# A change to a kernel

A Trainium2 kernel in raw Bass. Each change is traced through the code before it is run; then its result is given, and at the end why.

## The inputs

From the reference program:

~~~python
kernel_name = 'mk_xattn_ffn_d1_seqx_r4_1bff6b'
~~~

The reference program's inputs, by name, type and shape:

~~~text
x: float32 [4, 512, 512]
ctx_2048: float32 [4, 512, 512]
L0_xattn_Wq: float32 [512, 512]
L0_xattn_Wk: float32 [512, 512]
L0_xattn_Wv: float32 [512, 512]
L0_ffn_Wr: float32 [512, 7]
L0_ffn_br: float32 [7]
L0_ffn_gate_bias: float32 [7]
L0_ffn_Wup: float32 [7, 512, 512]
L0_ffn_bup: float32 [7, 512]
L0_ffn_Wgate: float32 [7, 512, 512]
L0_ffn_bgate: float32 [7, 512]
L0_ffn_Wdown: float32 [7, 512, 512]
L0_ffn_bdown: float32 [7, 512]
L0_ffn_Wsu: float32 [512, 512]
L0_ffn_bsu: float32 [512]
L0_ffn_Wsg: float32 [512, 512]
L0_ffn_bsg: float32 [512]
L0_ffn_Wsd: float32 [512, 512]
L0_ffn_bsd: float32 [512]
~~~

## The kernel

This version passes the check below. Parts that the changes do not touch are left out, as marked.

~~~python
from contextlib import ExitStack
import concourse.bass as bass
from concourse import mybir
FP32 = mybir.dt.float32
FP32R = mybir.dt.float32r
ALU = mybir.AluOpType
ACT = mybir.ActivationFunctionType
AX = mybir.AxisListType
P = 128
def moe_layer(nc, x, ctx_t, wq_t, wk_t, wv_t, w_all, b_up_gate, b_down, w_router, b_router, gate_bias, xn_dram,
              y_dram, out):
    TOKENS, D = x.shape
    BATCH = ctx_t.shape[0]
    SEQ = TOKENS // BATCH
    CTX = ctx_t.shape[3]
    DC = D // P
    HD = 16
    TILES = TOKENS // P
    BT = SEQ // P
    MT = CTX // P
    GROUPS = D // P
    HEADS = D // HD
    QUADS = 4
    UNITS = BATCH * GROUPS
    STEPS = 2 * MT
    ER = w_router.shape[2]
    LN_EPS, RMS_EPS = 1e-5, 1e-6
    EARLY = 2
    with ExitStack() as ctx:
        att = ExitStack()
        def sem(name):
            return ctx.enter_context(nc.semaphore(name))
        def sb(name, shape, dt=FP32):
            return ctx.enter_context(nc.sbuf_tensor(name, shape, dt))
        def asb(name, shape, dt=FP32):
            return att.enter_context(nc.sbuf_tensor(name, shape, dt))
        def ps(name, shape):
            return att.enter_context(nc.psum_tensor(name, shape, FP32))
# ... lines 39 to 44 left out
        raw_loaded = [sem(f"raw_loaded{m}") for m in range(3)]
# ... lines 46 to 52 left out
        mv2 = sb("mv2", [P, BT, 2])
        wq_hi, wq_lo = (asb(n, [P, GROUPS, DC, P], FP32R) for n in ("wq_hi", "wq_lo"))
        wk_hi, wk_lo = (asb(n, [P, GROUPS, DC, P], FP32R) for n in ("wk_hi", "wk_lo"))
        wv_hi, wv_lo = (asb(n, [P, DC, D], FP32R) for n in ("wv_hi", "wv_lo"))
        ctx_hi, ctx_lo = (asb(n, [P, DC, CTX], FP32R) for n in ("ctx_hi", "ctx_lo"))
        mv = asb("mv", [P, BT, 2])
        with ExitStack() as shared:
            q_raw, k_raw = (shared.enter_context(nc.sbuf_tensor(n, [P, EARLY, DC, P], FP32)) for n in ("q_raw", "k_raw"))
            v_raw = shared.enter_context(nc.sbuf_tensor("v_raw", [P, DC, D], FP32))
        probs = asb("probs", [P, 2, QUADS, SEQ])
        with ExitStack() as shared:
            q_raw2, k_raw2 = (shared.enter_context(nc.sbuf_tensor(n, [P, GROUPS - EARLY, DC, P], FP32))
                              for n in ("q_raw2", "k_raw2"))
# ... lines 66 to 80 stand in the diff
        bank_a, bank_b = ps("bank_a", [P, 512]), ps("bank_b", [P, 512])
        tr = ps("tr", [P, 512])
        x_first = [sem(f"x_first{t}") for t in range(BT)]
        x_rest, r_loaded = sem("x_rest"), sem("r_loaded")
        w_loaded = {n: sem(f"w_loaded_{n}") for n in ("k0", "q0", "v", "k1", "q1", "k2", "q2")}
        ctx_loaded, ctx_high, ctx_split = sem("ctx_loaded"), sem("ctx_high"), sem("ctx_split")
        w_high, w_split = sem("w_high"), sem("w_split")
        n2_ready, n2_stored = sem("n2_ready"), [sem("n2_stored0"), sem("n2_stored1")]
        ident_zero, ident_set, blocks_set, masks_set = (
            sem(n) for n in ("ident_zero", "ident_set", "blocks_set", "masks_set"))
        ones_set, zeros_set, y_filled = sem("ones_set"), sem("zeros_set"), sem("y_filled")
        power_set, mean_ready, rsqrt_ready = sem("power_set"), sem("mean_ready"), sem("rsqrt_ready")
        xn_ready, first_t, xt_high, xt_split = (sem(n) for n in ("xn_ready", "first_t", "xt_high", "xt_split"))
        first_v, v_ready = sem("first_v"), sem("v_ready")
        a_ready, a_free = sem("a_ready"), sem("a_free")
        b_ready, b_free = sem("b_ready"), sem("b_free")
        tr_ready, tr_free = sem("tr_ready"), sem("tr_free")
        sqq_done, sqk_done = sem("sqq_done"), sem("sqk_done")
        ssq_ready, ssk_ready = sem("ssq_ready"), sem("ssk_ready")
        rq_ready, rk_ready = sem("rq_ready"), sem("rk_ready")
# ... lines 101 to 106 stand in the diff
        def bcast(v, n):
            return v.rearrange("(a n) -> a n", a=1).to_broadcast([P, n])
        W_AT = {w: n for n, w in enumerate(("k0", "q0", "v", "q1", "k1", "q2", "k2", "q3", "k3"))}
        def batch_of(u):
            b, g = divmod(u, GROUPS)
            return b, g, b + 1 < BATCH, b >= 1
        def uses(bank):
            order = {"a": [("k", 0), ("k", 1)], "b": [("q", 0), ("q", 1), ("v", 0, 2)],
                     "tr": [("sum_k", 0), ("sum_q", 0), ("sum_q", 1)]}[bank]
            for u in range(UNITS):
                b, g, more, behind = batch_of(u)
                ahead = u + 2 < UNITS
                if bank == "a":
                    order += [("v", b + 1, 2 * g - 3)] * (more and g >= 2) + [("t", b + 1, 0)] * (more and g == 1)
                    order += [("k", u + 2)] * ahead
                elif bank == "b":
# ... lines 123 to 130 stand in the diff
                    order += [("gates", b - 1, 0)] * (behind and g == 2) + [("sum_q", u + 2)] * ahead
            if bank == "tr":
# ... lines 133 to 138 stand in the diff
        def _(pool):
            nc.gpsimd.memset(ident[:], 0.0).then_inc(ident_zero, 1)
            nc.gpsimd.memset(power[:], -0.5).then_inc(power_set, 1)
            pool.wait_ge(ident_zero, 1)
            nc.gpsimd.affine_select(out=ident[:], in_=ident[:], compare_op=ALU.not_equal, fill=1.0, base=0,
                                    pattern=[[-1, P]], channel_multiplier=1).then_inc(ident_set, 1)
            pool.wait_ge(power_set, 1)
            def root(n, half):
                pool.wait_ge(mean_ready, n + 1)
                nc.gpsimd.tensor_tensor(rsqrt[:, half], mean_sq[:, half], power[:], ALU.pow).then_inc(rsqrt_ready, 1)
            nc.gpsimd.memset(blocks[:], 1.0).then_inc(blocks_set, 1)
            pool.wait_ge(blocks_set, 1)
            at = blocks[:].rearrange("p (a n) -> p a n", n=HD)
            nc.gpsimd.affine_select(out=at, in_=at, compare_op=ALU.is_ge, fill=0.0, base=0,
                                    pattern=[[-HD, P // HD], [0, HD]], channel_multiplier=1).then_inc(blocks_set, 1)
            pool.wait_ge(blocks_set, 2)
# ... lines 155 to 170 stand in the diff
            def load_context(b):
                sp.dma_start(ctx_raw[:], ctx_t[b]).then_inc(ctx_loaded, 16)
            for t in range(BT):
                sp.dma_start(x_sb[:, t, :], x_v[:, t, :]).then_inc(x_first[t], 16)
            sp.dma_start(k_raw[:, 0], wk_t[:, 0]).then_inc(w_loaded["k0"], 16)
# ... lines 176 to 185 left out
            sp.dma_start(x_sb[:, BT:, :], x_v[:, BT:, :]).then_inc(x_rest, 16)
# ... lines 187 to 192 left out
            for b in range(1, BATCH):
# ... lines 194 to 196 left out
                else:
                    sp.dma_start(w_raw[:, 2], w_all[0, :, 2]).then_inc(raw_loaded[2], 16)
                    sp.wait_ge(b_ready, B_AT["q", UNITS - 1] + 1)
# ... lines 200 to 207 left out
            for par in range(2):
                sp.wait_ge(n2_stored[par], 16 * (TILES - BT) // 2)
        @block.tensor
        def _(pe):
            used = {"a": 0, "b": 0, "tr": 0}
            def begin(bank, at, use, free):
                assert at[use] == used[bank], (bank, use)
                used[bank] += 1
                if at[use]:
                    pe.wait_ge(free, at[use])
            def scored(u, s):
# ... lines 219 to 226 left out
                for part in (k_hi, k_lo):
                    for j in range(QUADS):
                        rows = slice(32 * j, 32 * j + 32)
                        last = nc.tensor.matmul(scores[:, j, :], part[rows, u % 2, ab, mt * P:(mt + 1) * P],
                                                q_st[rows, u % 2, ab, :], start=(part is k_hi), stop=(part is k_lo),
                                                skip_group_check=True)
                last.then_inc(sc_ready, 1)
            def weighed(t):
# ... lines 235 to 239 left out
                if g == 0 and ab == 0:
                    pe.wait_ge(v_ready, b * MT + mt + 1 + (t == 2))
                    pe.wait_ge(ones_set, min(b + 1, 2))
                for j in range(QUADS):
                    head = g * (P // HD) + 2 * j + ab
                    last = nc.tensor.matmul(o_ps[32 * j:32 * j + HD + 1, :], v_sb[b % 2][:, mt, head, :],
                                            probs[:, t % 2, j, :], start=(mt == 0), stop=(mt == MT - 1),
                                            skip_group_check=True)
                last.then_inc(pv_done, 1)
            def three(at, stat, mov, first, last):
                for a, b in ((0, 0), (0, 1), (1, 0)):
# ... lines 251 to 278 stand in the diff
                pe.wait_ge(ctx_split, b * MT + mt + 1)
                keys = slice(mt * P, (mt + 1) * P)
                for c in range(DC):
# ... lines 282 to 295 stand in the diff
                for t in range(BT):
                    last = nc.tensor.transpose(tr[:, t * P:(t + 1) * P], o_sb[:, t * P:(t + 1) * P], ident[:])
                last.then_inc(tr_ready, 1)
            def four_transposes(at, src):
# ... lines 300 to 302 left out
            def norm_transposes(b, i):
                if i:
                    begin("tr", TR_AT, ("t", b, i), tr_free)
                    at, ready = tr, tr_ready
                else:
                    begin("a", A_AT, ("t", b, i), a_free)
                    at, ready = bank_a, a_ready
                pe.wait_ge(xn_ready, tile_of(b, i) + 1)
                four_transposes(at, xn[:, i % 2, :]).then_inc(ready, 1)
            def norm2_transposes(b, i):
                begin("tr", TR_AT, ("l", b, i), tr_free)
                pe.wait_ge(n2_ready, tile_of(b, i) + 1)
                four_transposes(tr, xn[:, 2 + i % 2, :]).then_inc(tr_ready, 1)
            def gates(b, i):
                begin("tr", TR_AT, ("gates", b, i), tr_free)
                pe.wait_ge(tr_free, TR_AT["l", b, i + 1] + 1)
                for t in range(2):
                    for c in range(DC):
                        last = nc.tensor.matmul(tr[:, t * ER:(t + 1) * ER], xt2[:, t, c, :], wr[:, c, :],
                                                start=(c == 0), stop=(c == DC - 1), skip_group_check=True)
                last.then_inc(tr_ready, 1)
# ... lines 324 to 399 stand in the diff
                    scored(u, s)
# ... lines 401 to 406 stand in the diff
        @block.scalar
        def _(act):
            def high(name, dst, src, g):
                act.wait_ge(w_loaded[name], 16)
# ... lines 411 to 414 left out
            def norm_high(b, i):
                if i:
                    act.wait_ge(tr_ready, TR_AT["t", b, i] + 1)
                    xt_high_out(tr[:], i)
                else:
                    act.wait_ge(b_ready, B_AT["q", b * GROUPS - 1] + 1)
                    act.wait_ge(a_ready, A_AT["t", b, i] + 1)
# ... lines 422 to 437 stand in the diff
                act.wait_ge(a_free, A_AT["k", max(u - 1, 0)] + 1)
                act.wait_ge(r2k_ready, max(u, 1))
                nc.scalar.activation(r0[:], ssq[:], ACT.Ln).then_inc(act_step, 1)
            def log_k(u):
                act.wait_ge(ssk_ready, u + 1)
                if u:
                    act.wait_ge(b_free, B_AT["q", u] + 1)
                    act.wait_ge(r2q_ready, u + 1)
                nc.scalar.activation(r0[:], ssk[:], ACT.Ln).then_inc(act_step, 1)
# ... lines 447 to 449 left out
                act.wait_ge(act_step, steps[0])
            def root_q(u):
                logged()
                nc.scalar.activation(r0[:], r0[:], ACT.Exp, scale=-0.5).then_inc(rq_ready, 1)
# ... lines 454 to 468 stand in the diff
                if n:
                    act.wait_ge(tr_ready, TR_AT["out", (n - 1) // 2, (n - 1) % 2] + 1)
                nc.scalar.copy(o_sb[:], o_ps[:]).then_inc(o_evac, 1)
            def before_exp(u, s):
                b, g, more, behind = batch_of(u)
                nxt = u + 1 < UNITS
                if s == 0:
                    if nxt:
                        log_q(u + 1)
                elif s == 1:
                    if u:
                        group_out(u - 1, 1)
                    if nxt:
                        root_q(u + 1)
                elif s == 2:
# ... lines 484 to 508 stand in the diff
                act.wait_ge(first_v, n)
                nc.scalar.copy(v_sb[0][:, mt, :, 0:HD], scores[:, mt, :].rearrange("p (h d) -> p h d", d=HD))\
                  .then_inc(v_ready, 1)
            nc.scalar.preload_act_table_set("natural_log_exp_and_others")
            high("k0", wk_hi[:, 0], k_raw[:, 0], 0)
            act.wait_ge(ctx_loaded, 16)
            for mt in range(MT):
                keys = slice(mt * P, (mt + 1) * P)
                nc.scalar.activation(ctx_hi[:, :, keys], ctx_raw[:, :, keys], ACT.Copy).then_inc(ctx_high, 1)
            high("q0", wq_hi[:, 0], q_raw[:, 0], 0)
            for i in range(BT):
                act.wait_ge(first_t, i + 1)
                xt_high_out(scores[:, i, :], i)
            square_k(0)
# ... lines 523 to 536 stand in the diff
            for u in range(UNITS):
                for s in range(STEPS):
                    t = STEPS * u + s
                    before_exp(u, s)
# ... lines 541 to 544 left out
            group_out(UNITS - 1, 1)
        @block.vector
        def _(dve):
# ... lines 548 to 554 left out
            def take_tr(use):
                assert TR_AT[use] == taken[0], use
                taken[0] += 1
                dve.wait_ge(tr_ready, TR_AT[use] + 1)
            def stat(tile, to):
                done(nc.vector.bn_stats(stats[:], x_sb[:, tile, :]))
                done(nc.vector.bn_aggr(to, stats[:]))
            def ask_roots(of, half):
                nc.vector.tensor_scalar(mean_sq[:, half], of[:, :, 1], LN_EPS, None, ALU.add).then_inc(mean_ready, 1)
            def weight_low(name, lo, raw, hi, wait=True):
# ... lines 565 to 568 left out
                nc.vector.tensor_tensor(lo, raw, hi.bitcast(FP32), ALU.subtract).then_inc(w_split, 1)
# ... lines 570 to 573 left out
            def context_low(mt):
                keys = slice(mt * P, (mt + 1) * P)
                nc.vector.tensor_tensor(ctx_lo[:, :, keys], ctx_raw[:, :, keys], ctx_hi[:, :, keys].bitcast(FP32),
                                        ALU.subtract).then_inc(ctx_split, 1)
            def context_split(b, mt):
                if mt == 0:
                    dve.wait_ge(ctx_loaded, 16 * (b + 1))
                    dve.wait_ge(a_ready, A_AT["k", b * GROUPS - 1] + 1)
# ... lines 582 to 586 left out
            def norm(b, i):
                if i == 0:
                    dve.wait_ge(rsqrt_ready, (1, 2, 3, 5)[b])
                elif i == 2:
                    dve.wait_ge(a_ready, A_AT["t", b, 0] + 1)
                elif i == 3:
                    dve.wait_ge(tr_ready, TR_AT["t", b, 1] + 1)
                normed(xn[:, i % 2, :], tile_of(b, i), mv[:, i, 0:1], rsqrt[:, 0, i:i + 1]).then_inc(xn_ready, 1)
            def norm2(b, i):
# ... lines 596 to 599 left out
                normed(xn[:, 2 + i % 2, :], tile_of(b, i), mv2[:, i, 0:1], rsqrt[:, 1, i:i + 1]).then_inc(n2_ready, 1)
            def columns(i, src):
                return slice(i * P, (i + 1) * P), src.rearrange("p (c n) -> p c n", c=DC)
            def xt_low(src, i, high):
                dve.wait_ge(xt_high, high)
# ... lines 605 to 611 stand in the diff
                    dve.sem_inc(tr_free)
                else:
                    dve.wait_ge(a_ready, A_AT["t", b, i] + 1)
                    done(xt_low(bank_a[:], i, high))
                    dve.sem_inc(a_free)
                dve.sem_inc(xt_split)
            def norm_both(b, i):
                take_tr(("t", b, i))
                cols, src = columns(i, tr[:])
                done(nc.vector.tensor_copy(xt_hi[:, :, cols], src))
                done(nc.vector.tensor_tensor(xt_lo[:, :, cols], src, xt_hi[:, :, cols].bitcast(FP32), ALU.subtract))
                dve.sem_inc(tr_free)
                dve.sem_inc(xt_split)
            def norm2_out(b, i):
# ... lines 626 to 628 left out
                nc.vector.tensor_copy(xt2[:, i % 2], tr[:].rearrange("p (c n) -> p c n", c=DC)).then_inc(tr_free, 1)
            def gates_out(b, i):
                take_tr(("gates", b, i))
                t = tile_of(b, i)
                nc.vector.tensor_tensor(gate[:, t:t + 2, :], tr[:, 0:2 * ER].rearrange("p (t e) -> p t e", e=ER),
                                        brt[:].unsqueeze(1).to_broadcast([P, 2, ER]), ALU.add).then_inc(tr_free, 1)
            def v_out(b, mt):
                if mt % 2:
                    dve.wait_ge(a_ready, A_AT["v", b, mt] + 1)
                    src, free = bank_a, a_free
                else:
                    dve.wait_ge(b_ready, B_AT["v", b, mt] + 1)
# ... lines 641 to 644 left out
            def sums_q(u):
                take_tr(("sum_q", u))
                done(nc.vector.tensor_scalar(ssq[:], tr[:], HD * RMS_EPS, None, ALU.add))
                dve.sem_inc(tr_free)
                dve.sem_inc(ssq_ready)
            def sums_k(u):
                take_tr(("sum_k", u))
                done(nc.vector.tensor_scalar(ssk[:], tr[:], HD * RMS_EPS, None, ALU.add))
                dve.sem_inc(tr_free)
                dve.sem_inc(ssk_ready)
            def first_root_q(u):
                dve.wait_ge(rq_ready, u + 1)
                nc.vector.tensor_tensor(qn[:], bank_b[:], r0[:], ALU.mult).then_inc(b_free, 1)
            def first_root_k(u):
                dve.wait_ge(rk_ready, u + 1)
                nc.vector.tensor_tensor(kn[:], bank_a[:], r0[:], ALU.mult).then_inc(a_free, 1)
            def newton(at, sums):
                done(nc.vector.tensor_tensor(r2[:], sums[:], r2[:], ALU.mult))
                nc.vector.scalar_tensor_tensor(at[:], r2[:], -3.0, at[:], ALU.add, ALU.mult).then_inc(norm_done, 1)
            def newton_q(u):
                dve.wait_ge(r2q_ready, u + 1)
                dve.wait_ge(b_free, B_AT["q", u] + 1)
                newton(qn, ssq)
                dve.wait_ge(norm_done, 2 * u + 1 if u else 2)
            def newton_k(u):
                dve.wait_ge(r2k_ready, u + 1)
                dve.wait_ge(a_free, A_AT["k", u] + 1)
                newton(kn, ssk)
                dve.wait_ge(norm_done, 2 * u + 2 if u else 1)
# ... lines 674 to 677 left out
            def stack_q(u, ab):
# ... lines 679 to 681 left out
                nc.vector.scalar_tensor_tensor(q_st[:, u % 2, ab, :], twin[:], lower[:, 0:1], twin_hi[:].bitcast(FP32),
                                               ALU.mult, ALU.subtract).then_inc(q_stacked, 1)
            def stack_k(u, ab):
                twin_read(k_stacked)
                done(nc.vector.stream_shuffle(twin[:], kn[:], (UPPER_TWICE, LOWER_TWICE)[ab]))
                hi = k_hi[:, u % 2, ab, :]
                done(nc.vector.tensor_scalar(hi, twin[:], sign[:, 0:1], None, ALU.mult))
                nc.vector.scalar_tensor_tensor(k_lo[:, u % 2, ab, :], twin[:], sign[:, 0:1], hi.bitcast(FP32),
                                               ALU.mult, ALU.subtract).then_inc(k_stacked, 1)
            def finalize(u, ab):
# ... lines 692 to 697 left out
                dve.sem_inc(tr_free)
# ... lines 699 to 701 left out
            def step(u, s):
                b, g, more, behind = batch_of(u)
                nxt = u + 1 < UNITS
                coming = 1 if u == 0 else b + 2 if g == GROUPS - 1 else BATCH
                def stat1(i):
                    if coming < BATCH:
                        if u == 0 and i == 0:
                            dve.wait_ge(x_rest, 16)
                        stat(tile_of(coming, i), mv[:, i, :])
# ... lines 711 to 716 left out
                elif s == 1:
# ... lines 718 to 721 left out
                    if behind and g == 2:
                        norm2(b - 1, 1)
                    if behind and g == 3:
                        norm2_out(b - 1, 2)
                    if u < 2:
                        for n, hi, lo, raw in (("q", wq_hi, wq_lo, q_raw2), ("k", wk_hi, wk_lo, k_raw2)):
                            weight_split(f"{n}{u + EARLY}", hi[:, u + EARLY], lo[:, u + EARLY], raw[:, u])
                    if nxt:
                        first_root_q(u + 1)
                elif s == 2:
                    if more and g == 2:
# ... lines 733 to 740 stand in the diff
                        v_out(b + 1, 2 * g - 4)
                    if more and g == 2:
# ... lines 743 to 751 stand in the diff
                elif s == 4:
                    if behind and g == 2:
                        norm2_out(b - 1, 0)
# ... lines 755 to 802 stand in the diff
                        norm2(b - 1, 0)
                    if behind and g == 2:
                        norm2(b - 1, 3)
            for t in range(BT):
                dve.wait_ge(x_first[t], 16)
                stat(t, mv[:, t, :])
            ask_roots(mv, 0)
            nc.vector.memset(o_ps[:], 0.0).then_inc(masks_set, 1)
            dve.wait_ge(blocks_set, 3)
            done(nc.vector.tensor_reduce(lower[:], blocks[:].rearrange("p (j n) -> p j n", n=32)[:, :, HD],
# ... lines 813 to 819 left out
            for i in range(BT):
                normed(xn[:, i, :], i, mv[:, i, 0:1], rsqrt[:, 0, i:i + 1]).then_inc(xn_ready, 1)
# ... lines 822 to 843 left out
        TS = 2 * P
# ... lines 845 to 848 left out
        COLS = 2 * (MOST + NB)
        PART = (2 * TILES + 2 * NB) // 2
        RUNS = [(0, PART), (PART, 2 * TILES), (2 * TILES + 2 * NA, 3 * TILES)]
# ... lines 852 to 865 left out
        order, top = sb("order", [P, ER]), sb("top", [P, TILES])
        prob = sb("prob", [P, 2, TILES])
        before = sb("before", [P, P])
# ... lines 869 to 884 left out
        def two_banks(name):
            return ctx.enter_context(nc.psum_tensor(name, [P, 2, 2, TS], FP32))
        xt_ps, u_ps, z_ps, y_ps = two_banks("xt_ps"), two_banks("u_ps"), two_banks("z_ps"), two_banks("y_ps")
        y_v = y_ps[:].rearrange("p j a n -> p j (a n)")
        b_loaded = [sem("b_loaded0"), sem("b_loaded1")]
        var_ready, rstd_ready, gates_read = sem("var_ready"), sem("rstd_ready"), sem("gates_read")
        t2_ready, t2_done, gate_part, sel_ready, exp_ready = (
            sem(n) for n in ("t2_ready", "t2_done", "gate_part", "sel_ready", "exp_ready"))
# ... lines 893 to 907 left out
        def routed(engine, head, tile, first_tile=None):
# ... lines 909 to 912 left out
            def expert(j, par, nth, first, end):
                head(j, par, nth, first + NA)
                if first_tile is not None:
                    first_tile(j, first + NA, par)
                    first = first + 1
# ... lines 918 to 1014 left out
        def _(pe):
            def norm_transposes(t):
                pe.wait_ge(n2_ready, TILES - BT + t + 1)
                if t >= 2:
                    pe.wait_ge(t2_done, t - 1)
                else:
                    pe.wait_ge(xl_done, t + 1)
                bank = xt_ps[:, t % 2].rearrange("p a n -> p (a n)")
                for c in range(DC):
                    last = nc.tensor.transpose(bank[:, c * P:(c + 1) * P], y_sb[:, t % 2, c * P:(c + 1) * P], ident[:])
                last.then_inc(t2_ready, 1)
            def gates(t):
                pe.wait_ge(t2_done, t + 1)
                place = (s_sb, g_sb)[t % 2]
                at = z_ps[:, 0].rearrange("p a n -> p (a n)")[:, t * ER:(t + 1) * ER]
                for c in range(DC):
                    last = nc.tensor.matmul(at, place[:, c, 0:P], wr[:, c, :], start=(c == 0), stop=(c == DC - 1))
                last.then_inc(gate_part, 1)
            def three(out_ps, stat, mov, first, last):
                for a, b in ((0, 0), (0, 1), (1, 0)):
                    ins = nc.tensor.matmul(out_ps, stat[a], mov[b], start=(first and a + b == 0),
                                           stop=(last and a == 1), skip_group_check=True)
                return ins
# ... lines 1038 to 1049 left out
            def prefixes():
# ... lines 1051 to 1055 left out
                for t in range(TILES):
                    behind = [P, TILES - t, ER]
# ... lines 1058 to 1200 left out
        def _(dve):
# ... lines 1202 to 1232 left out
            def last_gates():
# ... lines 1234 to 1244 left out
                gates = z_ps[:, 0].rearrange("p a n -> p (a n)")[:, 0:BT * ER].rearrange("p (t e) -> p t e", e=ER)
# ... lines 1246 to 1304 left out
            def run_of(i):
                begin, end = RUNS[i]
# ... lines 1307 to 1313 left out
            def hot_cols(i):
# ... lines 1315 to 1322 left out
                last = nc.vector.tensor_tensor(hot_col[:, at, :], hot_col[:, at, :],
# ... lines 1324 to 1326 left out
            def table_out(w):
                dve.wait_ge(window_ready, w + 2)
                part = xt_ps[:, 0].rearrange("p a n -> p (a n)")[:, 0:COLS]
# ... lines 1330 to 1453 left out
~~~

## The check

Each version is built for the chip and then run in the instruction-level simulator with its race detector on. The run must end, and the outputs must be finite and agree with the reference within bounds. A version can fail by a data race, a semaphore race, a deadlock, NaN or inf, wrong values, a read of memory that it has not written, or a refusal by the build. The simulator fills memory that was never written with NaN and refuses most reads of bytes that still belong to an earlier tile. The race detector takes semaphore waits and drains, with what follows from them, as order. Queue order serves between TensorE's matmuls and transposes, except in the row-tile case below; on another engine it does not order a compute instruction's write after an earlier compute instruction's read, whatever the distance. It also counts as data races, when nothing orders them, two engines on one PSUM bank and 32-partition quadrant, reads included; two matmuls from different row tiles of one tiling mode into one bank and quadrant; and two Pool instructions in which different Q7 cores both read or both write the same 16 partitions, the cores being counted from each operand's start partition. A wait on an engine's compute instruction covers its earlier compute instructions. Most reads of SBUF or PSUM bytes last written under another tensor's name are refused, padding included.

## Change 1, to the kernel above

~~~diff
--- before.py
+++ after.py
@@ -66,15 +66,20 @@
         v_sb = [asb("v_sb1", [P, MT, HEADS, HD + 1]), asb("v_sb0", [P, MT, HEADS, HD + 1])][::-1]
         q_st = asb("q_st", [P, 2, 2, SEQ], FP32R)
         k_hi, k_lo = (asb(n, [P, 2, 2, CTX], FP32R) for n in ("k_hi", "k_lo"))
-        sq, ssq, ssk, r0, r2 = (asb(n, [P, SEQ]) for n in ("sq", "ssq", "ssk", "r0", "r2"))
+        with ExitStack() as shared:
+            sq = shared.enter_context(nc.sbuf_tensor("sq", [P, SEQ], FP32))
+        sq_lo = asb("sq_lo", [P, SEQ], FP32R)
+        ssq, ssk, r0, r2 = (asb(n, [P, SEQ]) for n in ("ssq", "ssk", "r0", "r2"))
         qn, kn, twin = (asb(n, [P, SEQ]) for n in ("qn", "kn", "twin"))
-        twin_hi = asb("twin_hi", [P, SEQ], FP32R)
+        twin_hi, sq_hi = (asb(n, [P, SEQ], FP32R) for n in ("twin_hi", "sq_hi"))
         xn = asb("xn", [P, 4, D])
         xt2 = asb("xt2", [P, 2, DC, P])
+        with ExitStack() as shared:
+            blocks = shared.enter_context(nc.sbuf_tensor("blocks", [P, P], FP32))
         o_sb = asb("o_sb", [P, SEQ])
         o_n = asb("o_n", [P, BT, QUADS, HD])
         rec = asb("rec", [P, BT, QUADS])
-        blocks = asb("blocks", [P, P])
+        blocks_r = asb("blocks_r", [P, P], FP32R)
         lower, sign = asb("lower", [P, 1]), asb("sign", [P, 1])
         scores = ps("scores", [P, QUADS, SEQ])
         o_ps = ps("o_ps", [P, SEQ])
@@ -101,6 +106,7 @@
         r2q_ready, r2k_ready = sem("r2q_ready"), sem("r2k_ready")
         norm_done, q_stacked, k_stacked = sem("norm_done"), sem("q_stacked"), sem("k_stacked")
         sc_ready, p_ready, pv_done, o_evac = (sem(n) for n in ("sc_ready", "p_ready", "pv_done", "o_evac"))
+        sq_high, sq_split = sem("sq_high"), sem("sq_split")
         dve_step, act_step = sem("dve_step"), sem("act_step")
         passed = sem("passed")
         block = att.enter_context(nc.Block())
@@ -123,8 +129,8 @@
                     order += [("v", b + 1, 2 * g - 4)] * (more and g >= 2) + [("q", u + 2)] * ahead
                 else:
                     order += [("t", b + 1, 2)] * (more and g == 2) + [("l", b - 1, 2)] * (behind and g == 3)
-                    order += [("out", u - 1, 1)] * (u > 0)
-                    order += [("sum_k", u + 1)] * (u + 1 < UNITS) + [("t", b + 1, 3)] * (more and g == 2)
+                    order += [("out", u - 1, 1)] * (u > 0) + [("t", b + 1, 3)] * (more and g == 2)
+                    order += [("sum_k", u + 1)] * (u + 1 < UNITS)
                     order += [("l", b - 1, 0), ("l", b - 1, 1)] * (behind and g == 2)
                     order += [("l", b - 1, 3), ("gates", b - 1, 2)] * (behind and g == 3)
                     order += [("out", u, 0)] + [("t", b + 1, 1)] * (more and g == 1)
@@ -133,6 +139,13 @@
                 order.append(("out", UNITS - 1, 1))
             return {use: n for n, use in enumerate(order)}
         A_AT, B_AT, TR_AT = uses("a"), uses("b"), uses("tr")
+        SUMS = [("sum_k", 0), ("sum_q", 0), ("sum_q", 1)]
+        for u in range(UNITS):
+            SUMS += [("sum_k", u + 1)] * (u + 1 < UNITS) + [("sum_q", u + 2)] * (u + 2 < UNITS)
+        SUM_AT = {use: n for n, use in enumerate(SUMS)}
+        K_TURNS = {6: (0, 4), 7: (4, 6), 0: (6, 10), 1: (10, 12)}
+        Q_TURNS = {2: (0, 4), 3: (4, 6), 4: (6, 10), 5: (10, 12)}
+        Q_TURNS_V = {3: (0, 4), 4: (4, 9), 5: (9, 12)}
         def tile_of(b, i):
             return b * BT + i
         @block.gpsimd
@@ -155,16 +168,51 @@
             nc.gpsimd.affine_select(out=at, in_=at, compare_op=ALU.is_ge, fill=0.0, base=HD - 1,
                                     pattern=[[HD, P // HD], [0, HD]], channel_multiplier=-1).then_inc(blocks_set, 1)
             nc.gpsimd.memset(v_sb[0][:, :, :, HD:], 1.0).then_inc(ones_set, 1)
+            pool.wait_ge(blocks_set, 3)
+            nc.gpsimd.tensor_copy(blocks_r[:], blocks[:]).then_inc(blocks_set, 1)
+            def square_parts(use):
+                n = SUM_AT[use]
+                pool.wait_ge(sqk_done if use[0] == "sum_k" else sqq_done, use[1] + 1)
+                if n:
+                    pool.wait_ge(tr_ready, TR_AT[SUMS[n - 1]] + 1)
+                nc.gpsimd.tensor_copy(sq_hi[:], sq[:]).then_inc(sq_high, 1)
+                pool.wait_ge(sq_high, n + 1)
+                nc.gpsimd.tensor_tensor(sq_lo[:], sq[:], sq_hi[:].bitcast(FP32), ALU.subtract).then_inc(sq_split, 1)
+            def root2_q(u):
+                pool.wait_ge(rq_ready, u + 1)
+                pool.wait_ge(norm_done, 2 * u if u else 1)
+                nc.gpsimd.tensor_tensor(r2[:], r0[:], r0[:], ALU.mult).then_inc(r2q_ready, 1)
+            def root2_k(u):
+                pool.wait_ge(rk_ready, u + 1)
+                if u:
+                    pool.wait_ge(norm_done, 2 * u + 1)
+                nc.gpsimd.tensor_tensor(r2[:], r0[:], r0[:], ALU.mult).then_inc(r2k_ready, 1)
             root(0, 0)
             nc.gpsimd.memset(xt2[:, 1], 0.0).then_inc(zeros_set, 1)
-            root(1, 0)
-            pool.wait_ge(w_split, len(W_AT))
-            nc.gpsimd.memset(v_sb[1][:, :, :, HD:], 1.0).then_inc(ones_set, 1)
-            root(2, 0)
-            root(3, 1)
-            root(4, 0)
-            root(5, 1)
-            root(6, 1)
+            square_parts(("sum_k", 0))
+            root2_k(0)
+            square_parts(("sum_q", 0))
+            root2_q(0)
+            square_parts(("sum_q", 1))
+            roots = 1
+            for u in range(UNITS):
+                b, g, more, behind = batch_of(u)
+                if u + 1 < UNITS:
+                    root2_q(u + 1)
+                    square_parts(("sum_k", u + 1))
+                if behind and g == 1:
+                    root(roots, 1)
+                    roots += 1
+                if u + 1 < UNITS:
+                    root2_k(u + 1)
+                if u + 2 < UNITS:
+                    square_parts(("sum_q", u + 2))
+                if u == 1:
+                    pool.wait_ge(w_split, len(W_AT))
+                    nc.gpsimd.memset(v_sb[1][:, :, :, HD:], 1.0).then_inc(ones_set, 1)
+                if u == 0 or (g == GROUPS - 1 and b + 2 < BATCH):
+                    root(roots, 0)
+                    roots += 1
         @block.sync
         def _(sp):
             x_v = x.rearrange("(t p) d -> p t d", p=P)
@@ -251,28 +299,30 @@
                     ins = nc.tensor.matmul(at, stat[a], mov[b], start=(first and a + b == 0), stop=(last and a == 1),
                                            skip_group_check=True)
                 return ins
-            def q_passes(u, part):
+            TURNS = [(c, a, b) for c in range(DC) for a, b in ((0, 0), (0, 1), (1, 0))]
+            def q_turns(u, first, end):
                 g = u % GROUPS
-                if part == 0:
+                if first == 0:
                     begin("b", B_AT, ("q", u), b_free)
                     pe.wait_ge(w_split, W_AT[f"q{g}"] + 1)
                     pe.wait_ge(xt_split, (u // GROUPS + 1) * BT)
-                turns = [(c, a, b) for c in range(DC) for a, b in ((0, 0), (0, 1), (1, 0))]
-                for c, a, b in turns[4 * part:4 * part + 4]:
+                for c, a, b in TURNS[first:end]:
                     last = nc.tensor.matmul(bank_b[:], (wq_hi, wq_lo)[a][:, g, c, :], (xt_hi, xt_lo)[b][:, c, :],
                                             start=(c == 0 and a + b == 0), stop=(c == DC - 1 and a == 1),
                                             skip_group_check=True)
-                if part == 2:
+                if end == len(TURNS):
                     last.then_inc(b_ready, 1)
-            def k_chunk(u, c):
+            def k_turns(u, first, end):
                 g = u % GROUPS
-                if c == 0:
+                if first == 0:
                     begin("a", A_AT, ("k", u), a_free)
                     pe.wait_ge(w_split, W_AT[f"k{g}"] + 1)
                     pe.wait_ge(ctx_split, (u // GROUPS + 1) * MT)
-                last = three(bank_a[:], (wk_hi[:, g, c, :], wk_lo[:, g, c, :]), (ctx_hi[:, c, :], ctx_lo[:, c, :]),
-                             c == 0, c == DC - 1)
-                if c == DC - 1:
+                for c, a, b in TURNS[first:end]:
+                    last = nc.tensor.matmul(bank_a[:], (wk_hi, wk_lo)[a][:, g, c, :], (ctx_hi, ctx_lo)[b][:, c, :],
+                                            start=(c == 0 and a + b == 0), stop=(c == DC - 1 and a == 1),
+                                            skip_group_check=True)
+                if end == len(TURNS):
                     last.then_inc(a_ready, 1)
             def v_all(at, b, mt):
                 pe.wait_ge(w_split, W_AT["v"] + 1)
@@ -282,14 +332,12 @@
                     last = three(at, (ctx_hi[:, c, keys], ctx_lo[:, c, keys]), (wv_hi[:, c, :], wv_lo[:, c, :]),
                                  c == 0, c == DC - 1)
                 return last
-            def sum_q(u):
-                begin("tr", TR_AT, ("sum_q", u), tr_free)
-                pe.wait_ge(sqq_done, u + 1)
-                nc.tensor.matmul(tr[:], blocks[:], sq[:], start=True, stop=True).then_inc(tr_ready, 1)
-            def sum_k(u):
-                begin("tr", TR_AT, ("sum_k", u), tr_free)
-                pe.wait_ge(sqk_done, u + 1)
-                nc.tensor.matmul(tr[:], blocks[:], sq[:], start=True, stop=True).then_inc(tr_ready, 1)
+            def sum_up(use):
+                begin("tr", TR_AT, use, tr_free)
+                pe.wait_ge(sq_split, SUM_AT[use] + 1)
+                nc.tensor.matmul(tr[:], blocks_r[:], sq_hi[:], start=True, stop=False, skip_group_check=True)
+                nc.tensor.matmul(tr[:], blocks_r[:], sq_lo[:], start=False, stop=True, skip_group_check=True)\
+                  .then_inc(tr_ready, 1)
             def out_transposes(u, ab):
                 begin("tr", TR_AT, ("out", u, ab), tr_free)
                 pe.wait_ge(o_evac, 2 * u + ab + 1)
@@ -324,76 +372,72 @@
             def between(u, s):
                 b, g, more, behind = batch_of(u)
                 ahead = u + 2 < UNITS
+                early_v = u == 0 or (more and g >= 2)
+                if s in (0, 1) and u + 1 < UNITS:
+                    k_turns(u + 1, *K_TURNS[s])
                 if s == 0:
-                    if u + 1 < UNITS:
-                        k_chunk(u + 1, 2)
                     if more and g == 2:
                         norm_transposes(b + 1, 2)
                     if behind and g == 3:
                         norm2_transposes(b - 1, 2)
-                elif s == 1:
-                    if u + 1 < UNITS:
-                        k_chunk(u + 1, 3)
-                    if u:
-                        out_transposes(u - 1, 1)
-                elif s == 2:
-                    if u + 1 < UNITS:
-                        sum_k(u + 1)
-                    if u == 0 or (more and g >= 2):
-                        use = ("v", b + 1, 2 * g - 4) if u else ("v", 0, 2)
-                        begin("b", B_AT, use, b_free)
-                        v_all(bank_b[:], *use[1:]).then_inc(b_ready, 1)
-                    if more and g == 2:
-                        norm_transposes(b + 1, 3)
-                elif s <= 5:
-                    if ahead:
-                        q_passes(u + 2, s - 3)
-                    if s == 3 and behind and g == 2:
-                        norm2_transposes(b - 1, 0)
-                    if s == 3 and behind and g == 3:
-                        norm2_transposes(b - 1, 3)
-                    if s == 4 and behind and g == 2:
-                        norm2_transposes(b - 1, 1)
-                    if s == 4 and behind and g == 3:
-                        gates(b - 1, 2)
-                    if s == 5:
-                        out_transposes(u, 0)
-                        if more and g >= 2:
-                            begin("a", A_AT, ("v", b + 1, 2 * g - 3), a_free)
-                            v_all(bank_a[:], b + 1, 2 * g - 3).then_inc(a_ready, 1)
-                        if more and g == 1:
-                            norm_transposes(b + 1, 0)
-                elif s == 6:
+                if s == 1 and u:
+                    out_transposes(u - 1, 1)
+                if s == 2 and early_v:
+                    use = ("v", b + 1, 2 * g - 4) if u else ("v", 0, 2)
+                    begin("b", B_AT, use, b_free)
+                    v_all(bank_b[:], *use[1:]).then_inc(b_ready, 1)
+                if s == 2 and more and g == 2:
+                    norm_transposes(b + 1, 3)
+                if s == 3 and u + 1 < UNITS:
+                    sum_up(("sum_k", u + 1))
+                turns = Q_TURNS_V if early_v else Q_TURNS
+                if ahead and s in turns:
+                    q_turns(u + 2, *turns[s])
+                if s == 3 and behind and g == 2:
+                    norm2_transposes(b - 1, 0)
+                if s == 3 and behind and g == 3:
+                    norm2_transposes(b - 1, 3)
+                if s == 4 and behind and g == 2:
+                    norm2_transposes(b - 1, 1)
+                if s == 4 and behind and g == 3:
+                    gates(b - 1, 2)
+                if s == 5:
+                    out_transposes(u, 0)
+                if s == 6:
                     if more and g == 1:
                         norm_transposes(b + 1, 1)
-                    if ahead:
-                        k_chunk(u + 2, 0)
                     if behind and g == 2:
                         gates(b - 1, 0)
-                elif ahead:
-                    k_chunk(u + 2, 1)
-                    sum_q(u + 2)
+                if s in (6, 7) and ahead and not (s == 6 and more and g == 1):
+                    k_turns(u + 2, *K_TURNS[s])
+                if s == 7 and ahead:
+                    sum_up(("sum_q", u + 2))
+            def after(u, s):
+                b, g, more, behind = batch_of(u)
+                if s == 5:
+                    if more and g >= 2:
+                        begin("a", A_AT, ("v", b + 1, 2 * g - 3), a_free)
+                        v_all(bank_a[:], b + 1, 2 * g - 3).then_inc(a_ready, 1)
+                    if more and g == 1:
+                        norm_transposes(b + 1, 0)
+                if s == 6 and more and g == 1:
+                    k_turns(u + 2, *K_TURNS[s])
             pe.wait_ge(ident_set, 1)
-            pe.wait_ge(blocks_set, 3)
-            k_chunk(0, 0)
-            k_chunk(0, 1)
+            pe.wait_ge(blocks_set, 4)
+            k_turns(0, 0, 6)
             for i in range(BT):
                 pe.wait_ge(xn_ready, i + 1)
                 four_transposes(scores[:, i, :], xn[:, i, :]).then_inc(first_t, 1)
-            k_chunk(0, 2)
-            k_chunk(0, 3)
-            sum_k(0)
-            for part in range(3):
-                q_passes(0, part)
+            k_turns(0, 6, 12)
+            q_turns(0, 0, 12)
+            sum_up(("sum_k", 0))
             v_all(scores[:, 0, :], 0, 0).then_inc(first_v, 1)
-            sum_q(0)
+            sum_up(("sum_q", 0))
             v_all(scores[:, 1, :], 0, 1).then_inc(first_v, 1)
             v_all(scores[:, 3, :], 0, 3).then_inc(first_v, 1)
-            for part in range(3):
-                q_passes(1, part)
-            k_chunk(1, 0)
-            k_chunk(1, 1)
-            sum_q(1)
+            q_turns(1, 0, 12)
+            k_turns(1, 0, 6)
+            sum_up(("sum_q", 1))
             pe.wait_ge(r_loaded, 48)
             for u in range(UNITS):
                 for s in range(STEPS):
@@ -401,6 +445,7 @@
                     between(u, s)
                     if u or s:
                         weighed(STEPS * u + s - 1)
+                    after(u, s)
             pe.wait_ge(p_ready, STEPS * UNITS)
             weighed(STEPS * UNITS - 1)
             out_transposes(UNITS - 1, 1)
@@ -422,16 +467,12 @@
                     xt_high_out(bank_a[:], i)
             def square_q(u):
                 act.wait_ge(b_ready, B_AT["q", u] + 1)
-                if u:
-                    before = ("sum_k", u - 1) if u > 1 else ("sum_q", 0)
-                    act.wait_ge(tr_ready, TR_AT[before] + 1)
-                else:
-                    act.wait_ge(tr_ready, TR_AT["sum_k", 0] + 1)
+                act.wait_ge(tr_ready, TR_AT[SUMS[SUM_AT["sum_q", u] - 1]] + 1)
                 nc.scalar.activation(sq[:], bank_b[:], ACT.Square).then_inc(sqq_done, 1)
             def square_k(u):
                 act.wait_ge(a_ready, A_AT["k", u] + 1)
                 if u:
-                    act.wait_ge(tr_ready, TR_AT["sum_q", u] + 1)
+                    act.wait_ge(tr_ready, TR_AT[SUMS[SUM_AT["sum_k", u] - 1]] + 1)
                 nc.scalar.activation(sq[:], bank_a[:], ACT.Square).then_inc(sqk_done, 1)
             def log_q(u):
                 act.wait_ge(ssq_ready, u + 1)
@@ -454,15 +495,6 @@
             def root_k(u):
                 logged()
                 nc.scalar.activation(r0[:], r0[:], ACT.Exp, scale=-0.5).then_inc(rk_ready, 1)
-            def root2_q(u):
-                act.wait_ge(rq_ready, u + 1)
-                act.wait_ge(norm_done, 2 * u if u else 1)
-                nc.scalar.activation(r2[:], r0[:], ACT.Square).then_inc(r2q_ready, 1)
-            def root2_k(u):
-                act.wait_ge(rk_ready, u + 1)
-                if u:
-                    act.wait_ge(norm_done, 2 * u + 1)
-                nc.scalar.activation(r2[:], r0[:], ACT.Square).then_inc(r2k_ready, 1)
             def group_out(u, ab):
                 n = 2 * u + ab
                 act.wait_ge(pv_done, (n + 1) * MT)
@@ -484,25 +516,18 @@
                     if nxt:
                         square_k(u + 1)
                 elif s == 3:
-                    if nxt:
-                        root2_q(u + 1)
                     if more and g == 2:
                         norm_high(b + 1, 3)
+                elif s == 4:
                     if nxt:
                         log_k(u + 1)
-                elif s == 4:
+                elif s == 5:
                     if nxt:
                         root_k(u + 1)
-                elif s == 5:
                     group_out(u, 0)
                 elif s == 6:
                     if more and g == 1:
                         norm_high(b + 1, 0)
-                    if nxt:
-                        root2_k(u + 1)
-                else:
-                    if more and g == 1:
-                        norm_high(b + 1, 1)
                     if u + 2 < UNITS:
                         square_q(u + 2)
             def first_v_out(n, mt):
@@ -523,14 +548,12 @@
             high("v", wv_hi[:], v_raw[:], 0)
             log_k(0)
             root_k(0)
-            root2_k(0)
             square_q(0)
             high("q1", wq_hi[:, 1], q_raw[:, 1], 1)
             high("k1", wk_hi[:, 1], k_raw[:, 1], 1)
             first_v_out(1, 0)
             log_q(0)
             root_q(0)
-            root2_q(0)
             first_v_out(2, 1)
             first_v_out(3, 3)
             square_q(1)
@@ -605,7 +628,7 @@
                 cols, src = columns(i, src)
                 return nc.vector.tensor_tensor(xt_lo[:, :, cols], src, xt_hi[:, :, cols].bitcast(FP32), ALU.subtract)
             def norm_low(b, i):
-                high = BT + 3 * (b - 1) + (1, 2, 0, 3)[i]
+                high = BT + 2 * (b - 1) + (1, 0, 0, 2)[i]
                 if i:
                     take_tr(("t", b, i))
                     done(xt_low(tr[:], i, high))
@@ -733,8 +756,6 @@
                         context_split(b + 1, 0)
                     if u:
                         finalize(u - 1, 1)
-                    if nxt:
-                        sums_k(u + 1)
                     if u == 0:
                         v_out(0, 2)
                     if more and g >= 2:
@@ -743,9 +764,11 @@
                         norm_low(b + 1, 3)
                     if more and g == 1:
                         norm(b + 1, 0)
+                    stat1(2)
                 elif s == 3:
                     if nxt:
                         newton_q(u + 1)
+                        sums_k(u + 1)
                         stack_q(u + 1, 0)
                     if more and g == 2:
                         context_split(b + 1, 1)
@@ -755,48 +778,48 @@
                     if behind and g == 3:
                         norm2_out(b - 1, 3)
                     if nxt:
-                        first_root_k(u + 1)
                         stack_q(u + 1, 1)
                     if more and g == 1:
                         norm(b + 1, 1)
                     if more and g == 2:
                         context_split(b + 1, 2)
                         context_split(b + 1, 3)
+                    stat1(3)
+                    if behind and g == 0:
+                        stat(tile_of(b - 1, 0), mv2[:, 0, :])
                 elif s == 5:
                     if behind and g == 2:
                         norm2_out(b - 1, 1)
                     if behind and g == 3:
                         gates_out(b - 1, 2)
+                    if nxt:
+                        first_root_k(u + 1)
                     finalize(u, 0)
                     if more and g >= 2:
                         v_out(b + 1, 2 * g - 3)
+                    if coming < BATCH:
+                        ask_roots(mv, 0)
                 elif s == 6:
                     if more and g == 1:
                         norm_low(b + 1, 0)
                     if nxt:
                         newton_k(u + 1)
-                        stack_k(u + 1, 0)
-                    stat1(2)
-                    if behind and g == 0:
-                        stat(tile_of(b - 1, 0), mv2[:, 0, :])
                     if more and g == 1:
                         norm(b + 1, 2)
+                        norm_both(b + 1, 1)
+                    if nxt:
+                        stack_k(u + 1, 0)
+                    if behind and g == 0:
+                        stat(tile_of(b - 1, 1), mv2[:, 1, :])
                     if behind and g == 2:
                         norm2(b - 1, 2)
                 else:
-                    if more and g == 1:
-                        norm_low(b + 1, 1)
                     if behind and g == 2:
                         gates_out(b - 1, 0)
                     if u + 2 < UNITS:
                         sums_q(u + 2)
                     if nxt:
                         stack_k(u + 1, 1)
-                    stat1(3)
-                    if coming < BATCH:
-                        ask_roots(mv, 0)
-                    if behind and g == 0:
-                        stat(tile_of(b - 1, 1), mv2[:, 1, :])
                     if more and g == 1:
                         norm(b + 1, 3)
                     if behind and g == 1:
~~~

### Trace

1. Hunks in order.
 - Allocation: `sq` leaves an inner stack and `sq_lo` follows; `sq_hi` is new; `blocks` leaves an inner stack and `o_sb` follows; `blocks_r` is new.
 - Semaphores `sq_high`, `sq_split`.
 - `uses("tr")`: `("t", b+1, 3)` now precedes `sum_k`. New `SUMS`, `SUM_AT`, `K_TURNS`, `Q_TURNS`, `Q_TURNS_V`.
 - Pool: `blocks_r` copy, `square_parts`, `root2_q`, `root2_k`, interleaved `root`.
 - PE: `q_turns`, `k_turns`, `sum_up`, new `between`, `after` and prologue.
 - ACT: `square_*` waits, `root2_*` removed, `log_k`, `root_k`, `square_q` moved, `norm_high(b+1, 1)` removed.
 - DVE: `norm_low` counts, `sums_k`, `first_root_k`, `stat1`, `ask_roots` moved; tile 1 goes to `norm_both`.

2. Overlay of `sq` and `sq_lo`. Both are 2048 bytes with SEQ = 512, so `sq_lo` may take the released bytes. ACT writes `sq`. Pool reads it into `sq_hi`, does `pool.wait_ge(sq_high, n + 1)`, then reads `sq` again and writes `sq_lo` in place, element on element. PE then reads `sq_lo`, which is the last name written. Does the next ACT write of `sq` overtake that read? `square_q(2)` waits on `TR_AT["sum_k", 1]`, and that increment sits on the second matmul, which reads `sq_lo`. `square_k(1)` waits on `("sum_q", 1)`. Each waits on its direct predecessor in `SUMS`, and PE had itself waited on `sq_split`, so Pool's reads are covered too. Closed. `sq_hi` is rewritten only after `tr_ready` of `SUMS[n - 1]`, so it is safe as well.

3. Overlay of `blocks` and `o_sb`. `blocks` is 512 bytes and `o_sb` 2048. The first `o_sb` write is `group_out(0, 0)`, behind `pv_done`. PE reaches any `weighed` only past `pe.wait_ge(blocks_set, 4)`, which covers Pool's copy out of `blocks`. DVE's reductions of `blocks` come before its stacking work, which the scores need. `nc.scalar.copy(o_sb[:], o_ps[:])` fills all 2048 bytes before a transpose reads them. No stale byte is left.

4. Operands. Pool's new instructions use SBUF only (`sq`, `sq_hi`, `sq_lo`, `blocks`, `blocks_r`, `r0`, `r2`). The Trainium skill says GpSimd cannot touch PSUM, and none of these operands is there. All start at partition 0, so each core keeps its own 16 partitions. `sum_up` has FP32R on both sides; `blocks_r` holds 0 and 1. `sq_hi + sq_lo` restores the square to split precision, the same form as the twin and weight splits. The skill does not say how Pool rounds to FP32R; this stays a small doubt. `start=True` on hi and `start=False` on lo add up in one bank.

5. `r0` and `r2`. Previously ACT did the squaring. `log_k(u)` overwrites `r0` after `r2q_ready >= u + 1` and `b_free`; `log_q(u)` after `r2k_ready` and `a_free`. `r2q_ready` and `r2k_ready` now come from Pool completions, so its reads are covered. Writes of `r2`: `root2_q(1)` waits `norm_done >= 2`, `root2_k(1)` waits 3, `root2_q(2)` waits 4. Newton increments run k0 = 1, q0 = 2, q1 = 3, k1 = 4. They match.

6. Does Pool's program order close a cycle? Prologue: parts k0, `root2_k(0)`, parts q0, `root2_q(0)`, parts q1. ACT's order is `square_k(0)`, `root_k(0)`, `square_q(0)`, `root_q(0)`, `square_q(1)`: the same. PE's order is `sum_k 0`, `sum_q 0`, `sum_q 1`, also the same.
 Trip u = 0: `root2_q(1)` needs `root_q(1)` at ACT s = 1; parts `sum_k 1` need `square_k(1)` at s = 2; PE sums at s = 3; DVE `sums_k(1)` at s = 3, after `newton_q(1)`; `log_k` at s = 4; `root_k` at s = 5; `root2_k(1)`; `first_root_k(1)` at DVE s = 5; `newton_k(1)` at s = 6; `square_q(2)` at s = 6; `sum_q 2` at PE s = 7. Every edge goes forward.

7. Roots. Pool: index 1 at u = 0, 2 at u = 3, 3 (half 1) at u = 5, 4 at u = 7, 5 at u = 9, 6 at u = 13. This is the former sequence of halves, and `(1, 2, 3, 5)[b]` still fits. `ask_roots(mv, 0)` at s = 5 comes after `stat1(3)` at s = 4. The line asking for half 1 is left out, probably among the unprinted s = 0 and s = 1 lines; `norm2(b - 1, 0)` at g = 1, s = 7 needs it before. Pool's root stands before `root2_k(u + 1)`, needed only at s = 6, so an ask at s = 0 or 1 cannot block. The ones memset at u = 1 waits for nine splits, the last made at DVE u = 1, s = 1.

8. The `tr` sequence against PE and DVE. Case g = 2, u = 6: PE issues t2 at s = 0, `out(5,1)` at s = 1, t3 at s = 2, `sum_k 7` at s = 3, l0, l1, `out(6,0)`, gates 0, `sum_q 8`. DVE takes `finalize(5,1)` and `norm_low(2,3)` at s = 2, `sums_k` at s = 3, l0 at 4, l1 and `finalize(6,0)` at 5, gates and `sums_q` at 7. That explains the swapped lines of `uses`.
 Case g = 1: `out(u,0)` at s = 5, t1 at s = 6, `sum_q` at s = 7; DVE `finalize`, `norm_both`, `sums_q`. Case g = 3: l2, out, `sum_k`, l3, gates 2, `out(u,0)`, also equal. Asserts and `tr_free` counts hold.

9. Banks a and b. `K_TURNS` splits 0–4, 4–6, 6–10, 10–12: twelve matmuls, one `start`. For g = 1 the first four move to `after(u, 6)`, since bank_a holds t0 until `norm_low(b+1, 0)` at DVE s = 6; ACT's `norm_high` at s = 6 feeds it and needs `q(u+2)` complete at PE s = 5 and t0 from `after(u, 5)`. No loop. For g >= 2 the v use at `after(u, 5)` awaits `first_root_k(u+1)`, which depends on ACT s = 5. In bank_b, `q(u+2)` starts at s = 2, behind `first_root_q(u+1)` at DVE s = 1, or at s = 3 after v. For u = 6, `q_turns(8)` at s = 3 needs all `xt_split` of batch 2; t3's low follows ACT's `norm_high` at s = 3, whose exponent precursor PE has already scored. The turns still make twelve.

10. Tile 1 through `norm_both`. Could it overwrite `xt_hi` while `q(u+2)` reads? `norm_low(b+1, 0)` ran earlier on DVE and waited `xt_high`, which ACT raised after `b_ready` of that same q. Ordered. ACT now raises `xt_high` twice per batch: BT + 1 for tile 0, BT + 2 for tile 3, as `(1, 0, 0, 2)` counts.

11. Earlier statistics: `stat(tile_of(b - 1, 0), ...)` at g = 0, s = 4 follows `finalize(u - 1, 1)` at s = 2, with `newton_q`'s waits between, so the residual tile is complete. The `mv` rows change at u = 0 or g = 3, away from the norms at g = 1. Closed.

12. Space grows by about 2 KiB net from `sq_hi`; the total cannot be formed from the printed lines. Two more semaphores are far from proof of excess.

13. Weighing: no certain fault was found. The riskiest access is Pool's in-place `sq_lo` over `sq`, closed by `act.wait_ge(tr_ready, TR_AT[SUMS[SUM_AT["sum_q", u] - 1]] + 1)` and its k twin. What remains is the unprinted space total and Pool's FP32R rounding. The forecast is a pass.

Verdict before the run: it passes the check (chance of passing: 79 in 100).

### Result

The version passed the check. It also gave the right result on a Trainium2 chip.

## Why change 1 passed

A near version failed with a data race:

~~~text
RaceCondition: Single-core race (core 0)
READ(blocks) without proper synchronization with prior op WRITE(blocks) which is Pool instruction #11, but this READ is only synchronized with Pool instructions through #10.
Prior Instruction I-63 :  PL TensorScalarAffineSelect wait:S[blocks_set]>=2 out=[dt.float32@blocks_set:[[128, 128], [1, 128]]] in=[R[Pool_zero], dt.float32@blocks_set:[[128, 128], [1, 128]]] base=15 pattern=[[16, 8], [0, 16]] channel_multiplier=-1 compare_op=AluOpType.is_ge fill_value=nan  update:S[blocks_set]++1
[cut]
~~~

From that version to this one:

~~~diff
--- before.py
+++ after.py
@@ -169,4 +169,5 @@
                                     pattern=[[HD, P // HD], [0, HD]], channel_multiplier=-1).then_inc(blocks_set, 1)
             nc.gpsimd.memset(v_sb[0][:, :, :, HD:], 1.0).then_inc(ones_set, 1)
+            pool.wait_ge(blocks_set, 3)
             nc.gpsimd.tensor_copy(blocks_r[:], blocks[:]).then_inc(blocks_set, 1)
             def square_parts(use):
~~~

The easiest place to break is the new Pool copy `nc.gpsimd.tensor_copy(blocks_r[:], blocks[:])`. It reads what the second `affine_select` on `blocks` has just written, with only the memset of `v_sb[0]` between them.

In this version `pool.wait_ge(blocks_set, 3)` stands directly before the copy. The count is the memset (1), the first select (2) and the second select (3), so a wait for 3 covers the last write. The copy then raises `blocks_set` to 4, which PE awaits with `pe.wait_ge(blocks_set, 4)`.

The near version lacks only that wait. Its message names the unordered write: `TensorScalarAffineSelect` with `wait:S[blocks_set]>=2`, `base=15` and an update of `blocks_set`. That is the second select. The READ was synchronised only through Pool #10, and the write is #11. The message does not name the reading instruction; the added line, the only difference, stands directly before the copy, and no other Pool instruction reads `blocks` after that write, so it is the copy.

The rule comes from the check and the message: Pool program order alone does not order this read after the write. Both operands start at partition 0, so each core rereads its own 16 partitions. The skill's stale-read hazard concerns partitions written by a different core, so harm on a chip from the near version is unclear, and no chip run of it is shown.

The `sq`/`sq_lo` overlay holds through the `sq_high` wait in `square_parts` and the `tr_ready` waits in `square_q` and `square_k`.

The trace in hindsight. The forecast was right. Step 2 decided most of it, closing the in-place `sq_lo` overlay by its real waits. One gap is an omission: step 3 covers who may overwrite `blocks` after the copy, and step 4 covers the copy's operands, but neither asks whether the copy sees the second select's write, nor quotes `pool.wait_ge(blocks_set, 3)`, the line the near version lacked.

Step 7 guessed where half 1 is asked for, step 11 assumed the body of `finalize`, and step 8 relied on unprinted lines for where DVE takes tile 2. The result settles step 12's space doubt and, for the tested inputs, step 4's doubt over Pool's FP32R rounding.

To carry over. When a change adds a Pool instruction that reads a buffer just written by an earlier Pool instruction, count the producer's semaphore increments and check for a wait at that count, or for a drain or a wait on a later Pool compute instruction, before the read; under this check Pool program order alone did not serve.
